# A first hand-scheduled kernel for layernorm, grouped cross-attention and a block-scaled gated FFN: five engine programs, split-float32r matmuls, and attention for the second batch pair woven into the first FFN block

A Trainium2 kernel in raw Bass, reviewed for correctness before it was run.

## The reference

~~~python
import numpy as np
import jax
import jax.numpy as jnp
def _softmax(x, axis=-1):
    return jax.nn.softmax(x, axis=axis)
def _gelu(x):
    return jax.nn.gelu(x, approximate=True)
def _silu(x):
    return jax.nn.silu(x)
def _sigmoid(x):
    return jax.nn.sigmoid(x)
def _layernorm(x, axis=-1, eps=1e-05):
    m = jnp.mean(x, axis=axis, keepdims=True)
    v = jnp.var(x, axis=axis, keepdims=True)
    return (x - m) / jnp.sqrt(v + eps)
def _scatter_add(tgt, idx, src, axis=0):
    return tgt.at[idx].add(src)
def _segment_sum(src, seg, n):
    return jax.ops.segment_sum(src, seg, n)
kernel_name = 'mk_xattn_ffn_d1_seqx_r8_5beb38'
def setup_inputs(seed: int=0):
    np.random.seed(seed)
    _w = jnp.asarray
    def _rec_inputs():
        import jax
        import jax.numpy as jnp
        _rk = jax.random.key(seed)
        x = -0.0003929 + 0.9999 * jax.random.normal(jax.random.fold_in(_rk, 1), (4, 256, 512), jnp.float32)
        _lenS = 256 - jax.random.randint(jax.random.fold_in(_rk, 7), (4,), 0, max(1, 256 // 4) + 1, jnp.int32)
        _lenS2 = 64 - jax.random.randint(jax.random.fold_in(_rk, 8), (4,), 0, max(1, 64 // 4) + 1, jnp.int32)
        _ctx_1024P = jax.random.normal(jax.random.fold_in(_rk, 11), (4, 16, 128), jnp.float32)
        _ctx_1024c = jax.random.dirichlet(jax.random.fold_in(_rk, 511), 0.3 * jnp.ones((16,), jnp.float32), (4, 64))
        _ctx_1024t = jnp.einsum('bsk,bkd->bsd', _ctx_1024c, _ctx_1024P)
        _ctx_1024t = _ctx_1024t * jax.lax.rsqrt(jnp.mean(jnp.square(_ctx_1024t)) + 1e-12) * 0.953939
        ctx_1024 = -1.39393e-06 + 0.999914 * (_ctx_1024t + 0.3 * jax.random.normal(jax.random.fold_in(_rk, 611), (4, 64, 128), jnp.float32))
        _validS = jnp.arange(256)[None, :] < _lenS[:, None]
        _validS2 = jnp.arange(64)[None, :] < _lenS2[:, None]
        _causal = jnp.tril(jnp.ones((256, 256), dtype=bool))
        mask_SxS2_ff0 = jnp.where(jnp.ones((256, 64), dtype=bool), 0.0, -1000000000.0).astype(jnp.float32)
        return (x, ctx_1024, mask_SxS2_ff0)
    x, ctx_1024, mask_SxS2_ff0 = _rec_inputs()
    def _L0_xattn_setup():
        import math
        import jax, jax.numpy as jnp
        import numpy as np
        N_HEADS = 32
        N_KV_HEADS = 8
        N_REP = N_HEADS // N_KV_HEADS
        HEAD_DIM = 512 // N_HEADS
        key = jax.random.key(seed)
        kq, kk, kv = jax.random.split(key, 3)
        B, S, T = (2, 256, 256)
        q = jax.random.normal(kq, (B, S, N_HEADS * HEAD_DIM), dtype=jnp.float32)
        k = jax.random.normal(kk, (B, T, N_KV_HEADS * HEAD_DIM), dtype=jnp.float32)
        v = jax.random.normal(kv, (B, T, N_KV_HEADS * HEAD_DIM), dtype=jnp.float32)
        mask = jnp.zeros((S, T), dtype=jnp.float32)
        return {'q': q, 'k': k, 'v': v, 'start_pos': 0, 'mask': mask}
    _L0_xattn_all = _L0_xattn_setup()
    _L0_xattn_in = {k: v for k, v in _L0_xattn_all.items() if k in ()}
    del _L0_xattn_all
    def _L0_ffn_setup():
        import jax, jax.numpy as jnp
        import numpy as np
        BS = 128
        FP8_MAX = 448.0
        def act_quant(x):
            T, K = x.shape
            xb = x.reshape(T, K // BS, BS)
            amax = jnp.max(jnp.abs(xb), axis=-1)
            scale = amax / FP8_MAX + 1e-12
            xq = (xb / scale[:, :, None]).reshape(T, K)
            return (xq, scale)
        def linear_dsv3(x, wq, w_scale):
            T, K = x.shape
            N = wq.shape[0]
            xq, xs = act_quant(x)
            xdq = (xq.reshape(T, K // BS, BS) * xs[:, :, None]).reshape(T, K)
            wdq = (wq.reshape(N // BS, BS, K // BS, BS) * w_scale[:, None, :, None]).reshape(N, K)
            return xdq @ wdq.T
        key = jax.random.key(seed)
        ks = jax.random.split(key, 4)
        DIM, INTER = (512, 1792)
        def make_qweight(k, n, m):
            w = jax.random.normal(k, (n, m), dtype=jnp.float32) * 0.02
            wb = w.reshape(n // BS, BS, m // BS, BS)
            amax = jnp.max(jnp.abs(wb), axis=(1, 3))
            scale = amax / FP8_MAX + 1e-12
            wq = (wb / scale[:, None, :, None]).reshape(n, m)
            return (wq, scale)
        x = jax.random.normal(ks[0], (2, 128, DIM), dtype=jnp.float32)
        w1, w1_scale = make_qweight(ks[1], INTER, DIM)
        w3, w3_scale = make_qweight(ks[2], INTER, DIM)
        w2, w2_scale = make_qweight(ks[3], DIM, INTER)
        return {'x': x, 'w1': w1, 'w1_scale': w1_scale, 'w3': w3, 'w3_scale': w3_scale, 'w2': w2, 'w2_scale': w2_scale}
    _L0_ffn_all = _L0_ffn_setup()
    _L0_ffn_in = {k: v for k, v in _L0_ffn_all.items() if k in ('w1', 'w1_scale', 'w3', 'w3_scale', 'w2', 'w2_scale')}
    del _L0_ffn_all
    return {'x': x, 'ctx_1024': ctx_1024, 'mask_SxS2_ff0': mask_SxS2_ff0, 'L0_ffn_w1': _L0_ffn_in['w1'], 'L0_ffn_w1_scale': _L0_ffn_in['w1_scale'], 'L0_ffn_w3': _L0_ffn_in['w3'], 'L0_ffn_w3_scale': _L0_ffn_in['w3_scale'], 'L0_ffn_w2': _L0_ffn_in['w2'], 'L0_ffn_w2_scale': _L0_ffn_in['w2_scale']}
def reference(x, ctx_1024, mask_SxS2_ff0, L0_ffn_w1, L0_ffn_w1_scale, L0_ffn_w3, L0_ffn_w3_scale, L0_ffn_w2, L0_ffn_w2_scale):
    import jax
    import jax.numpy as jnp
    def _L0_xattn_ref(q, k, v, start_pos, mask):
        import math
        import jax, jax.numpy as jnp
        import numpy as np
        N_HEADS = 32
        N_KV_HEADS = 8
        N_REP = N_HEADS // N_KV_HEADS
        HEAD_DIM = 512 // N_HEADS
        b, s, _ = q.shape
        t = k.shape[1]
        xq = q.reshape(b, s, N_KV_HEADS, N_REP, HEAD_DIM)
        xk = k.reshape(b, t, N_KV_HEADS, HEAD_DIM)
        xv = v.reshape(b, t, N_KV_HEADS, HEAD_DIM)
        scores = jnp.einsum('bsgrd,btgd->bgrst', xq, xk) / math.sqrt(HEAD_DIM)
        scores = scores + mask
        probs = jax.nn.softmax(scores.astype(jnp.float32), axis=-1).astype(q.dtype)
        out = jnp.einsum('bgrst,btgd->bsgrd', probs, xv)
        return out.reshape(b, s, N_HEADS * HEAD_DIM)
    def _L0_ffn_ref(x, w1, w1_scale, w3, w3_scale, w2, w2_scale):
        import jax, jax.numpy as jnp
        import numpy as np
        BS = 128
        FP8_MAX = 448.0
        def act_quant(x):
            T, K = x.shape
            xb = x.reshape(T, K // BS, BS)
            amax = jnp.max(jnp.abs(xb), axis=-1)
            scale = amax / FP8_MAX + 1e-12
            xq = (xb / scale[:, :, None]).reshape(T, K)
            return (xq, scale)
        def linear_dsv3(x, wq, w_scale):
            T, K = x.shape
            N = wq.shape[0]
            xq, xs = act_quant(x)
            xdq = (xq.reshape(T, K // BS, BS) * xs[:, :, None]).reshape(T, K)
            wdq = (wq.reshape(N // BS, BS, K // BS, BS) * w_scale[:, None, :, None]).reshape(N, K)
            return xdq @ wdq.T
        B, S, D = x.shape
        xf = x.reshape(-1, D)
        g = linear_dsv3(xf, w1, w1_scale)
        u = linear_dsv3(xf, w3, w3_scale)
        h = jax.nn.silu(g) * u
        y = linear_dsv3(h, w2, w2_scale)
        return y.reshape(B, S, D)
    x = x + _L0_xattn_ref(_layernorm(x, axis=-1), ctx_1024, ctx_1024, 0, mask_SxS2_ff0)
    x = x + _L0_ffn_ref(_layernorm(x, axis=-1), L0_ffn_w1, L0_ffn_w1_scale, L0_ffn_w3, L0_ffn_w3_scale, L0_ffn_w2, L0_ffn_w2_scale)
    return x
_drawn_inputs = setup_inputs
def setup_inputs(seed=0):
    import zlib
    import numpy as np
    out = dict(_drawn_inputs(seed))
    spreads = {'mask_SxS2_ff0': (0.0, 0.649)}
    factors = {'L0_ffn_w1_scale': 8.0, 'L0_ffn_w3_scale': 8.0, 'L0_ffn_w2_scale': 8.0}
    for name, (base, spread) in spreads.items():
        noise = np.random.default_rng([zlib.crc32(name.encode()), seed]).standard_normal(out[name].shape)
        drawn = base * np.exp(spread * noise) if base else spread * noise
        out[name] = jnp.asarray(drawn.astype(out[name].dtype))
    for name, factor in factors.items():
        out[name] = (out[name] * factor).astype(out[name].dtype)
    return out
~~~

## The kernel

A first version; none has passed the check yet.

The kernel computes both residual layers in one launch, with features on partitions and tokens along the free axis. The operands of the large products are split into high and low float32r parts, so a few fast passes give nearly fp32 accuracy. Attention for batches 0 and 1 runs first; attention for batches 2 and 3 is then spread over the 21 slots of each half of the first FFN block, so that TensorE stays busy. Weights stream through a three-slot staging buffer and a seven-slot ring. All ordering is by hand-counted semaphores, with register loops of two trips.

~~~python
from contextlib import ExitStack
import numpy as np
import concourse.bass as bass
from concourse import mybir
F32 = mybir.dt.float32
F32R = mybir.dt.float32r
I32 = mybir.dt.int32
ALU = mybir.AluOpType
ACT = mybir.ActivationFunctionType
AX = mybir.AxisListType
P = 128
B, S, T, D, INTER = 4, 256, 64, 512, 1792
OCTS = D // P
GROUPS = 8
HALVES = T // 32
TB = S // 32
BLOCK = 2 * S
CHUNKS = INTER // P
STEPS = CHUNKS // 2
SLOTS = 3 * STEPS
UNITS = 3 * CHUNKS
RING = 7
STAGE = 3
AHEAD = 3
SEEDS = 3
EPS = 1e-5
RSQRT_MAGIC = float(0x5F3759DF)
FRONT = [5 + 3 * g // 2 for g in range(GROUPS)]
def group_in(slot, shift):
    return FRONT.index(slot - shift) if slot - shift in FRONT else None
def build(nc, xq, xr, kd, vd, mask, sel, scales, w1, w3, w2, out):
    with ExitStack() as ctx:
        def sb(name, shape, dt=F32):
            return ctx.enter_context(nc.sbuf_tensor(name, shape, dt))
        def sem(name):
            return ctx.enter_context(nc.semaphore(name))
        x_q = sb("x_q", [P, OCTS, S])
        res = [sb(f"res{k}", [P, OCTS, BLOCK]) for k in range(2)]
        xn_hi = [sb(f"xn_hi{k}", [P, OCTS, BLOCK], F32R) for k in range(2)]
        xn_lo = [sb(f"xn_lo{k}", [P, OCTS, BLOCK], F32R) for k in range(2)]
        q_split = sb("q_split", [P, 2, OCTS, S], F32R)
        k_raw = sb("k_raw", [P, GROUPS * HALVES, P])
        v_raw = sb("v_raw", [P, GROUPS * HALVES, P])
        k_hi = sb("k_hi", [P, GROUPS * HALVES, P], F32R)
        k_lo = sb("k_lo", [P, GROUPS * HALVES, P], F32R)
        v_hi = sb("v_hi", [P, GROUPS * HALVES, P], F32R)
        v_lo = sb("v_lo", [P, GROUPS * HALVES, P], F32R)
        mask_raw = sb("mask_raw", [P, S])
        mask_split = sb("mask_split", [P, S], F32R)
        sel_raw = sb("sel_raw", [P, HALVES, P])
        sel_r = sb("sel_r", [P, HALVES, P], F32R)
        ones = sb("ones", [P, P])
        zeros = sb("zeros", [P, BLOCK], mybir.dt.bfloat16)
        fsum = sb("fsum", [P, 2, S])
        fsum1 = sb("fsum1", [P, S])
        xc = [sb(f"xc{k}", [P, OCTS, S]) for k in range(2)]
        xsq = sb("xsq", [P, OCTS, S])
        var8 = sb("var8", [P, TB])
        shifted = sb("shifted", [P, TB], I32)
        rs8 = sb("rs8", [P, TB])
        newton = sb("newton", [P, TB])
        rstd = sb("rstd", [P, S])
        max16 = sb("max16", [P, HALVES, TB])
        max8 = sb("max8", [P, TB])
        max_rows = sb("max_rows", [P, S])
        shifted_s = sb("shifted_s", [P, 2, HALVES, S])
        e = sb("e", [P, 2, HALVES, S])
        e_hi = sb("e_hi", [P, 2, HALVES, S], F32R)
        e_lo = sb("e_lo", [P, 2, HALVES, S], F32R)
        sum16 = sb("sum16", [P, 2, HALVES, TB])
        sum8 = sb("sum8", [P, 2, 2, TB])
        inv8 = sb("inv8", [P, 2, TB])
        inv_rows = sb("inv_rows", [P, S])
        att = sb("att", [P, S])
        w_raw = sb("w_raw", [P, STAGE, 4, P])
        w_hi = sb("w_hi", [P, RING, 4, P], F32R)
        w_lo = sb("w_lo", [P, RING, 4, P], F32R)
        scl = sb("scl", [P, CHUNKS + 1, 3, 4])
        th = sb("th", [P, BLOCK])
        tg = sb("tg", [P, BLOCK])
        h = sb("h", [P, 2, BLOCK])
        h_hi = sb("h_hi", [P, 2, BLOCK], F32R)
        h_lo = sb("h_lo", [P, 2, BLOCK], F32R)
        bank = [ctx.enter_context(nc.psum_tensor(f"bank{k}", [P, BLOCK], F32)) for k in range(8)]
        y_ps, g_ps, u_ps = bank[0:4], bank[4], bank[5]
        mean_ps = bank[7][:, S:2 * S]
        s_banks = {True: [bank[6], g_ps], False: [bank[6], bank[6]]}
        a_banks = {True: [bank[7], u_ps], False: [bank[7], bank[7]]}
        in_const = sem("in_const")
        in_xq = sem("in_xq")
        in_xr = [sem(f"in_xr{k}") for k in range(2)]
        in_k = sem("in_k")
        in_v = sem("in_v")
        in_w = [sem(f"in_w{k}") for k in range(STAGE)]
        out_done = sem("out_done")
        const_set = sem("const_set")
        const_act = sem("const_act")
        mask_done = sem("mask_done")
        scl_done = sem("scl_done")
        dve_link = sem("dve_link")
        ln_sum = sem("ln_sum")
        ln_stat = sem("ln_stat")
        ln_xc = sem("ln_xc")
        ln_sq = sem("ln_sq")
        ln_xn = sem("ln_xn")
        q_hi_done = sem("q_hi_done")
        q_lo_done = sem("q_lo_done")
        k_hi_done = sem("k_hi_done")
        k_lo_done = sem("k_lo_done")
        v_hi_done = sem("v_hi_done")
        v_lo_done = sem("v_lo_done")
        s_done = sem("s_done")
        s_taken = sem("s_taken")
        e_done = sem("e_done")
        e_hi_done = sem("e_hi_done")
        e_lo_done = sem("e_lo_done")
        e_summed = sem("e_summed")
        pv_done = sem("pv_done")
        a_taken = sem("a_taken")
        res_done = sem("res_done")
        xn_hi_done = sem("xn_hi_done")
        xn_lo_done = sem("xn_lo_done")
        wd_done = sem("wd_done")
        w_hi_done = sem("w_hi_done")
        w_lo_done = sem("w_lo_done")
        g_done = sem("g_done")
        u_done = sem("u_done")
        y_step = sem("y_step")
        th_done = sem("th_done")
        tg_done = sem("tg_done")
        h_done = sem("h_done")
        h_hi_done = sem("h_hi_done")
        h_lo_done = sem("h_lo_done")
        y_taken = sem("y_taken")
        GU0, Y0 = 1, 2
        LINKS_LN = 1 + 1 + 4 + 3 * SEEDS + 1 + 1
        LINKS = 2 * LINKS_LN + GROUPS * 4 + OCTS * 2
        def chunk(blk, i, j):
            return CHUNKS * blk + STEPS * i + j
        def unit_ahead(blk, i, slot):
            u = UNITS * blk + SLOTS * i + slot + AHEAD
            return u, not (isinstance(u, int) and u >= 2 * UNITS)
        block = ctx.enter_context(nc.Block())
        @block.sync
        def _(sp):
            def load_query(b):
                if b > 0:
                    sp.wait_ge(ln_xc, 2 * b - 1)
                sp.dma_start(x_q[:, :, :], xq[b, :, :, :]).then_inc(in_xq, 16)
            def load_keys_values(b):
                if b > 0:
                    sp.wait_ge(k_lo_done, b)
                sp.dma_start(k_raw[:, :, :], kd[b, :, :, :]).then_inc(in_k, 16)
                if b > 0:
                    sp.wait_ge(v_lo_done, b)
                sp.dma_start(v_raw[:, :, :], vd[b, :, :, :]).then_inc(in_v, 16)
            def load_residual(b):
                sp.dma_start(res[b // 2][:, :, (b % 2) * S:(b % 2 + 1) * S], xr[b, :, :, :])\
                  .then_inc(in_xr[b // 2], 16)
            def load_unit(u):
                n, kind = u % UNITS // 3, u % 3
                if u >= STAGE:
                    sp.wait_ge(w_lo_done, u - STAGE + 1)
                sp.dma_start(w_raw[:, u % STAGE, :, :], [w1, w3, w2][kind][n, :, :, :])\
                  .then_inc(in_w[u % STAGE], 16)
            def store_block(blk):
                for o in range(OCTS):
                    sp.wait_ge(y_taken, OCTS * blk + o + 1)
                    sp.dma_start(out[blk, :, o, :], res[blk][:, o, :]).then_inc(out_done, 16)
            load_query(0)
            load_keys_values(0)
            sp.dma_start(mask_raw[:, :], mask).then_inc(in_const, 16)
            sp.dma_start(sel_raw[:, :, :], sel).then_inc(in_const, 16)
            sp.dma_start(scl[:, :, :, :], scales).then_inc(in_const, 16)
            load_residual(0)
            load_residual(1)
            for u in range(AHEAD):
                load_unit(u)
            load_query(1)
            load_keys_values(1)
            load_residual(2)
            load_residual(3)
            load_query(2)
            load_keys_values(2)
            for u in range(AHEAD, 2 * UNITS):
                load_unit(u)
                if u == SLOTS:
                    load_query(3)
                    load_keys_values(3)
                if u == UNITS + 2 * STAGE:
                    store_block(0)
            store_block(1)
            sp.wait_ge(out_done, 16 * 2 * OCTS)
        @block.tensor
        def _(pe):
            def stat(count):
                pe.wait_ge(ln_sum, count)
                pe.matmul(mean_ps, ones[:, :], fsum1[:, :], start=True, stop=True).then_inc(ln_stat, 1)
            def scores(b, g, two):
                n = GROUPS * b + g
                if g == 0:
                    pe.wait_ge(k_hi_done, b + 1)
                    pe.wait_ge(k_lo_done, b + 1)
                    pe.wait_ge(q_hi_done, b + 1)
                pe.wait_ge(q_lo_done, n + 1)
                if g >= (2 if two else 1):
                    pe.wait_ge(s_taken, n - (1 if two else 0))
                dst = s_banks[two][g % 2]
                q = q_split[:, g % 2, g // 2, :]
                for half in range(HALVES):
                    d, k = dst[:, half * S:(half + 1) * S], HALVES * g + half
                    pe.matmul(d, sel_r[:, half, :], mask_split[:, :], start=True, stop=False)
                    pe.matmul(d, k_hi[:, k, :], q, start=False, stop=False)
                    last = pe.matmul(d, k_lo[:, k, :], q, start=False, stop=True)
                last.then_inc(s_done, 1)
            def values(b, g, two):
                n, o = GROUPS * b + g, g // 2
                if g == 0:
                    pe.wait_ge(v_hi_done, b + 1)
                    pe.wait_ge(v_lo_done, b + 1)
                if g % 2 == 0 and o >= (2 if two else 1):
                    pe.wait_ge(a_taken, OCTS * b + o - (1 if two else 0))
                pe.wait_ge(e_hi_done, n + 1)
                pe.wait_ge(e_lo_done, n + 1)
                d = a_banks[two][o % 2][:, 0:S]
                for half in range(HALVES):
                    k = HALVES * g + half
                    hi, lo = e_hi[:, g % 2, half, :], e_lo[:, g % 2, half, :]
                    pe.matmul(d, v_hi[:, k, :], hi, start=(g % 2 == 0 and half == 0), stop=False)
                    pe.matmul(d, v_hi[:, k, :], lo, start=False, stop=False)
                    last = pe.matmul(d, v_lo[:, k, :], hi, start=False, stop=(g % 2 == 1 and half == HALVES - 1))
                last.then_inc(pv_done, 1)
            def attention(b, slot, two):
                if slot == 0:
                    stat(4 * b + 1)
                if slot == 2:
                    stat(4 * b + 2)
                g = group_in(slot, -1)
                if g is not None:
                    scores(b, g, two)
                g = group_in(slot, 2)
                if g is not None:
                    values(b, g, two)
                if slot == 18:
                    stat(4 * b + 3)
                if slot == 20:
                    stat(4 * b + 4)
            def hidden_half(blk, i, j, kind):
                n, ring = chunk(blk, i, j), (3 * j + kind) % RING
                pe.wait_ge(w_hi_done, 3 * n + kind + 1)
                pe.wait_ge(w_lo_done, 3 * n + kind + 1)
                if j > 0:
                    pe.wait_ge([tg_done, h_done][kind], n)
                dst = [g_ps, u_ps][kind]
                for o in range(OCTS):
                    hi, lo = xn_hi[blk][:, o, :], xn_lo[blk][:, o, :]
                    pe.matmul(dst[:, :], w_hi[:, ring, o, :], hi, start=(o == 0), stop=False)
                    pe.matmul(dst[:, :], w_hi[:, ring, o, :], lo, start=False, stop=False)
                    last = pe.matmul(dst[:, :], w_lo[:, ring, o, :], hi, start=False, stop=(o == OCTS - 1))
                last.then_inc([g_done, u_done][kind], 1)
            def output_step(blk, i, j):
                n, ring = chunk(blk, i, j), (3 * j + 2) % RING
                pe.wait_ge(w_hi_done, 3 * n + 3)
                pe.wait_ge(w_lo_done, 3 * n + 3)
                pe.wait_ge(h_hi_done, n + 1)
                pe.wait_ge(h_lo_done, n + 1)
                hi, lo = h_hi[:, j % 2, :], h_lo[:, j % 2, :]
                for o in range(OCTS):
                    y = y_ps[o][:, :]
                    pe.matmul(y, w_hi[:, ring, o, :], hi, start=False, stop=False, skip_group_check=True)
                    pe.matmul(y, w_hi[:, ring, o, :], lo, start=False, stop=False, skip_group_check=True)
                    last = pe.matmul(y, w_lo[:, ring, o, :], hi, start=False, stop=False, skip_group_check=True)
                last.then_inc(y_step, 1)
            def seed(blk):
                for o in range(OCTS):
                    z = pe.matmul(y_ps[o][:, :], zeros[:, 0:P], zeros[:, :], start=True, stop=True,
                                  skip_group_check=True)
                    if blk == 0:
                        z.then_inc([y_step, y_step, g_done, u_done][o], 1)
            def ffn(blk, i, attend):
                for j in range(STEPS):
                    hidden_half(blk, i, j, 0)
                    if attend:
                        attention(2 + i, 3 * j, False)
                    hidden_half(blk, i, j, 1)
                    if attend:
                        attention(2 + i, 3 * j + 1, False)
                    if j > 0:
                        output_step(blk, i, j - 1)
                    if attend:
                        attention(2 + i, 3 * j + 2, False)
                output_step(blk, i, STEPS - 1)
            pe.wait_ge(const_set, 2)
            pe.wait_ge(const_act, 2)
            pe.wait_ge(mask_done, 1)
            with pe.Fori(0, 2) as b:
                for slot in range(SLOTS):
                    attention(b, slot, True)
            pe.wait_ge(xn_hi_done, 2)
            pe.wait_ge(xn_lo_done, 2)
            seed(0)
            with pe.Fori(0, 2) as i:
                ffn(0, i, True)
            pe.wait_ge(xn_hi_done, 4)
            pe.wait_ge(xn_lo_done, 4)
            pe.wait_ge(y_taken, OCTS)
            seed(1)
            with pe.Fori(0, 2) as i:
                ffn(1, i, False)
        @block.vector
        def _(dve):
            def attention(b, slot, k, off, two):
                n_links = [LINKS * b + links_before(slot)]
                stream = res[k][:, :, bass.ds(off, S)]
                def link(ins):
                    n_links[0] = n_links[0] + 1
                    ins.then_inc(dve_link, 1)
                    dve.wait_ge(dve_link, n_links[0])
                def octet_sums(src):
                    link(dve.tensor_tensor(fsum[:, :, :], src[:, 0:2, :], src[:, 2:4, :], ALU.add))
                    dve.tensor_tensor(fsum1[:, :], fsum[:, 0, :], fsum[:, 1, :], ALU.add).then_inc(ln_sum, 1)
                def centre(src, which):
                    dve.wait_ge(ln_stat, 4 * b + 2 * which + 1)
                    dve.tensor_tensor(xc[which][:, :, :], src, mean_ps.unsqueeze(1).broadcast_to([P, OCTS, S]),
                                      ALU.subtract).then_inc(ln_xc, 1)
                def normalise(which, scale):
                    dve.wait_ge(ln_stat, 4 * b + 2 * which + 2)
                    link(dve.tensor_reduce(var8[:, :], mean_ps.rearrange("p (a b) -> p a b", b=32), AX.X, ALU.max,
                                           apply_transpose=True))
                    link(dve.tensor_scalar(var8[:, :], var8[:, :], EPS, None, ALU.add))
                    link(dve.tensor_scalar(shifted[:, :], var8[:, :].bitcast(I32), 1, None, ALU.logical_shift_right))
                    link(dve.tensor_scalar(rs8[:, :].bitcast(I32), shifted[:, :], -1.0, RSQRT_MAGIC,
                                           ALU.mult, ALU.add))
                    for _ in range(SEEDS):
                        link(dve.scalar_tensor_tensor(out=newton[:, :], in0=rs8[:, :], scalar=-0.5, in1=rs8[:, :],
                                                      op0=ALU.mult, op1=ALU.mult))
                        link(dve.tensor_tensor(newton[:, :], newton[:, :], var8[:, :], ALU.mult))
                        link(dve.scalar_tensor_tensor(out=rs8[:, :], in0=newton[:, :], scalar=1.5, in1=rs8[:, :],
                                                      op0=ALU.add, op1=ALU.mult))
                    link(dve.tensor_scalar(rs8[:, :], rs8[:, :], scale, None, ALU.mult))
                    link(dve.transpose(rstd[:, :].rearrange("p (a b) -> p a b", b=32),
                                       rs8[:, :].unsqueeze(2).broadcast_to([P, TB, 32])))
                    dve.tensor_tensor(xc[which][:, :, :], xc[which][:, :, :],
                                      rstd[:, :].unsqueeze(1).broadcast_to([P, OCTS, S]), ALU.mult).then_inc(ln_xn, 1)
                def front(g):
                    s = s_banks[two][g % 2][:, :]
                    dve.wait_ge(s_done, GROUPS * b + g + 1)
                    link(dve.tensor_reduce(max16[:, :, :].rearrange("p h j -> p (h j)"),
                                           s.rearrange("p (a b) -> p a b", b=32), AX.X, ALU.max,
                                           apply_transpose=True))
                    link(dve.tensor_tensor(max8[:, :], max16[:, 0, :], max16[:, 1, :], ALU.max))
                    link(dve.transpose(max_rows[:, :].rearrange("p (a b) -> p a b", b=32),
                                       max8[:, :].unsqueeze(2).broadcast_to([P, TB, 32])))
                    dve.tensor_tensor(shifted_s[:, g % 2, :, :], s.rearrange("p (h s) -> p h s", h=HALVES),
                                      max_rows[:, :].unsqueeze(1).broadcast_to([P, HALVES, S]),
                                      ALU.subtract).then_inc(s_taken, 1)
                def back(g):
                    dve.wait_ge(e_done, GROUPS * b + g + 1)
                    link(dve.tensor_reduce(sum16[:, g % 2, :, :].rearrange("p h j -> p (h j)"),
                                           e[:, g % 2, :, :].rearrange("p h (a b) -> p (h a) b", b=32), AX.X, ALU.add,
                                           apply_transpose=True))
                    dve.tensor_tensor(sum8[:, g // 2 % 2, g % 2, :], sum16[:, g % 2, 0, :], sum16[:, g % 2, 1, :], ALU.add).then_inc(e_summed, 1)
                def octet(o):
                    dve.wait_ge(e_summed, GROUPS * b + 2 * o + 2)
                    link(dve.reciprocal(inv8[:, :, :].rearrange("p g j -> p (g j)"),
                                        sum8[:, o % 2, :, :].rearrange("p g j -> p (g j)")))
                    link(dve.transpose(inv_rows[:, :].rearrange("p (a g b) -> p a g b", g=2, b=16),
                                       inv8[:, :, :].rearrange("p g j -> p j g").unsqueeze(3)
                                       .broadcast_to([P, TB, 2, 16])))
                    dve.wait_ge(pv_done, GROUPS * b + 2 * o + 2)
                    dve.tensor_tensor(att[:, :], a_banks[two][o % 2][:, 0:S], inv_rows[:, :],
                                      ALU.mult).then_inc(a_taken, 1)
                    dve.wait_ge(a_taken, OCTS * b + o + 1)
                    dve.tensor_tensor(res[k][:, o, bass.ds(off, S)], res[k][:, o, bass.ds(off, S)], att[:, :],
                                      ALU.add).then_inc(res_done, 1)
                if slot == 0:
                    dve.wait_ge(in_xq, 16 * b + 16)
                    octet_sums(x_q[:, :, :])
                if slot == 1:
                    centre(x_q[:, :, :], 0)
                if slot == 2:
                    dve.wait_ge(ln_sq, 2 * b + 1)
                    octet_sums(xsq[:, :, :])
                if slot == 3:
                    normalise(0, 0.25)
                g = group_in(slot, 0)
                if g is not None:
                    front(g)
                g = group_in(slot, 1)
                if g is not None:
                    back(g)
                g = group_in(slot, 3)
                if g is not None and g % 2 == 1:
                    octet(g // 2)
                if slot == 18:
                    dve.wait_ge(res_done, OCTS * b + OCTS)
                    octet_sums(stream)
                if slot == 19:
                    centre(stream, 1)
                    dve.wait_ge(ln_sq, 2 * b + 2)
                    octet_sums(xsq[:, :, :])
                if slot == 20:
                    normalise(1, 1.0)
            def links_before(slot):
                n = 0
                for s in range(slot):
                    n += {0: 1, 2: 1, 3: LINKS_LN - 2, 18: 1, 19: 1, 20: LINKS_LN - 2}.get(s, 0)
                    n += 3 * (group_in(s, 0) is not None) + (group_in(s, 1) is not None)
                    n += 2 * ((group_in(s, 3) or 0) % 2)
                return n
            def dequantise(blk, i, slot):
                u, there = unit_ahead(blk, i, slot)
                if not there:
                    return
                n, kind = (STEPS * i + (slot + AHEAD) // 3), slot % 3
                if isinstance(n, int):
                    n = n % CHUNKS if n > CHUNKS else n
                w = w_raw[:, slot % STAGE, :, :]
                dve.wait_ge(in_w[slot % STAGE], 16 * (UNITS // STAGE * blk + SLOTS // STAGE * i
                                                      + (slot + AHEAD) // STAGE + 1))
                dve.tensor_tensor(w, w, scl[:, bass.ds(n, 1), kind, :].rearrange("p a o -> p (a o)")
                                  .unsqueeze(2).broadcast_to([P, 4, P]), ALU.mult).then_inc(wd_done, 1)
            def gate(n):
                dve.wait_ge(th_done, n + 1)
                dve.scalar_tensor_tensor(out=tg[:, :], in0=th[:, :], scalar=1.0, in1=g_ps[:, :],
                                         op0=ALU.add, op1=ALU.mult).then_inc(tg_done, 1)
            def hidden(n, j):
                dve.wait_ge(u_done, n + 1 + GU0)
                dve.wait_ge(tg_done, n + 1)
                dve.tensor_tensor(h[:, j % 2, :], tg[:, :], u_ps[:, :], ALU.mult).then_inc(h_done, 1)
            def ffn(blk, i, attend):
                for j in range(STEPS):
                    n = chunk(blk, i, j)
                    for third in range(3):
                        slot = 3 * j + third
                        dequantise(blk, i, slot)
                        if third == 0:
                            gate(n)
                        if third == 1:
                            hidden(n, j)
                        if attend:
                            attention(2 + i, slot, 1, S * i, False)
            def output(blk):
                dve.wait_ge(y_step, CHUNKS * (blk + 1) + Y0)
                for o in range(OCTS):
                    dve.tensor_tensor(res[blk][:, o, :], y_ps[o][:, :], res[blk][:, o, :],
                                      ALU.add).then_inc(y_taken, 1)
            dve.wait_ge(in_const, 48)
            dve.wait_ge(const_act, 2)
            dve.tensor_tensor(mask_split[T:P, :], mask_raw[T:P, :], mask_split[T:P, :],
                              ALU.subtract).then_inc(mask_done, 1)
            dve.tensor_scalar(scl[:, :, 2, :], scl[:, :, 2, :], 0.5, None, ALU.mult).then_inc(scl_done, 1)
            dve.wait_ge(in_xr[0], 32)
            with dve.Fori(0, 2) as b:
                for slot in range(SLOTS):
                    attention(b, slot, 0, S * b, True)
            dve.wait_ge(scl_done, 1)
            for u in range(AHEAD):
                dequantise(0, -1, SLOTS - AHEAD + u)
            dve.wait_ge(in_xr[1], 32)
            with dve.Fori(0, 2) as i:
                ffn(0, i, True)
            output(0)
            for i in range(2):
                ffn(1, i, False)
            output(1)
        @block.scalar
        def _(act):
            def attention(b, slot, k, off):
                if slot == 0:
                    act.wait_ge(in_k, 16 * b + 16)
                    act.activation(k_hi[:, :, :], k_raw[:, :, :], ACT.Copy).then_inc(k_hi_done, 1)
                if slot == 1:
                    act.wait_ge(ln_xc, 2 * b + 1)
                    act.activation(xsq[:, :, :], xc[0][:, :, :], ACT.Square).then_inc(ln_sq, 1)
                    act.wait_ge(in_v, 16 * b + 16)
                    act.activation(v_hi[:, :, :], v_raw[:, :, :], ACT.Copy).then_inc(v_hi_done, 1)
                if slot == 3:
                    act.wait_ge(ln_xn, 2 * b + 1)
                    act.activation(q_split[0:64, 0, :, :], xc[0][0:64, :, :], ACT.Copy)
                    act.activation(q_split[64:P, 1, :, :], xc[0][64:P, :, :], ACT.Copy).then_inc(q_hi_done, 1)
                g = group_in(slot, 0)
                if g is not None:
                    n = GROUPS * b + g
                    act.wait_ge(s_taken, n + 1)
                    if g >= 2:
                        act.wait_ge(e_lo_done, n - 1)
                    act.activation(e[:, g % 2, :, :], shifted_s[:, g % 2, :, :], ACT.Exp).then_inc(e_done, 1)
                    act.wait_ge(e_done, n + 1)
                    if g >= 2:
                        act.wait_ge(pv_done, n - 1)
                    act.activation(e_hi[:, g % 2, :, :], e[:, g % 2, :, :], ACT.Copy).then_inc(e_hi_done, 1)
                if slot == 19:
                    act.wait_ge(ln_xc, 2 * b + 2)
                    act.activation(xsq[:, :, :], xc[1][:, :, :], ACT.Square).then_inc(ln_sq, 1)
                if slot == 20:
                    act.wait_ge(ln_xn, 2 * b + 2)
                    act.activation(xn_hi[k][:, :, bass.ds(off, S)], xc[1][:, :, :], ACT.Copy).then_inc(xn_hi_done, 1)
            def split_unit(blk, i, slot):
                u, there = unit_ahead(blk, i, slot)
                if not there:
                    return
                n, kind = chunk(blk, i, 0) + (slot + AHEAD - RING) // 3, (slot + AHEAD - RING) % 3
                if not isinstance(i, int) or blk > 0:
                    act.wait_ge([g_done, u_done, y_step][kind], n + 1 + [GU0, GU0, Y0][kind])
                act.wait_ge(wd_done, u + 1)
                act.activation(w_hi[:, (slot + AHEAD) % RING, :, :], w_raw[:, slot % STAGE, :, :],
                               ACT.Copy).then_inc(w_hi_done, 1)
            def ffn(blk, i, attend):
                for j in range(STEPS):
                    n = chunk(blk, i, j)
                    for third in range(3):
                        slot = 3 * j + third
                        if third == 0:
                            act.wait_ge(g_done, n + 1 + GU0)
                            act.activation(th[:, :], g_ps[:, :], ACT.Tanh, scale=0.5).then_inc(th_done, 1)
                        if third == 2:
                            act.wait_ge(h_done, n + 1)
                            act.activation(h_hi[:, j % 2, :], h[:, j % 2, :], ACT.Copy).then_inc(h_hi_done, 1)
                        split_unit(blk, i, slot)
                        if attend:
                            attention(2 + i, slot, 1, S * i)
            act.wait_ge(in_const, 48)
            act.activation(sel_r[:, :, :], sel_raw[:, :, :], ACT.Copy).then_inc(const_act, 1)
            act.activation(mask_split[:, :], mask_raw[:, :], ACT.Copy).then_inc(const_act, 1)
            with act.Fori(0, 2) as b:
                for slot in range(SLOTS):
                    attention(b, slot, 0, S * b)
            for u in range(AHEAD):
                split_unit(0, -1, SLOTS - AHEAD + u)
            with act.Fori(0, 2) as i:
                ffn(0, i, True)
            for i in range(2):
                ffn(1, i, False)
        @block.gpsimd
        def _(pool):
            def low(dst, whole, high):
                return pool.tensor_tensor(dst, whole, high.bitcast(F32), ALU.subtract)
            def attention(b, slot, k, off, own_last):
                if slot == 0:
                    pool.wait_ge(k_hi_done, b + 1)
                    low(k_lo[:, :, :], k_raw[:, :, :], k_hi[:, :, :]).then_inc(k_lo_done, 1)
                if slot == 3:
                    pool.wait_ge(*own_last)
                    pool.wait_ge(q_hi_done, b + 1)
                    for g in range(GROUPS):
                        if g > 0:
                            pool.wait_ge(q_lo_done, GROUPS * b + g)
                        own = slice(64 * (g % 2), 64 * (g % 2) + 64)
                        other = slice(64 - 64 * (g % 2), P - 64 * (g % 2))
                        low(q_split[other, g % 2, g // 2, :], xc[0][own, g // 2, :],
                            q_split[own, g % 2, g // 2, :]).then_inc(q_lo_done, 1)
                    pool.wait_ge(q_lo_done, GROUPS * b + GROUPS)
                if slot == 4:
                    pool.wait_ge(v_hi_done, b + 1)
                    low(v_lo[:, :, :], v_raw[:, :, :], v_hi[:, :, :]).then_inc(v_lo_done, 1)
                g = group_in(slot, 0)
                if g is not None:
                    pool.wait_ge(e_hi_done, GROUPS * b + g + 1)
                    low(e_lo[:, g % 2, :, :], e[:, g % 2, :, :], e_hi[:, g % 2, :, :]).then_inc(e_lo_done, 1)
                if slot == 20:
                    pool.wait_ge(xn_hi_done, b + 1)
                    low(xn_lo[k][:, :, bass.ds(off, S)], xc[1][:, :, :],
                        xn_hi[k][:, :, bass.ds(off, S)]).then_inc(xn_lo_done, 1)
            def split_unit(blk, i, slot):
                u, there = unit_ahead(blk, i, slot)
                if not there:
                    return
                pool.wait_ge(w_hi_done, u + 1)
                low(w_lo[:, (slot + AHEAD) % RING, :, :], w_raw[:, slot % STAGE, :, :],
                    w_hi[:, (slot + AHEAD) % RING, :, :]).then_inc(w_lo_done, 1)
            def ffn(blk, i, attend):
                for j in range(STEPS):
                    n = chunk(blk, i, j)
                    for third in range(3):
                        slot = 3 * j + third
                        if third == 2:
                            pool.wait_ge(h_hi_done, n + 1)
                            low(h_lo[:, j % 2, :], h[:, j % 2, :], h_hi[:, j % 2, :]).then_inc(h_lo_done, 1)
                        split_unit(blk, i, slot)
                        if attend:
                            attention(2 + i, slot, 1, S * i, (w_lo_done, unit_ahead(blk, i, slot)[0] + 1))
            pool.memset(ones[:, :], 1.0 / D).then_inc(const_set, 1)
            pool.memset(zeros[:, :], 0.0).then_inc(const_set, 1)
            with pool.Fori(0, 2) as b:
                for slot in range(SLOTS):
                    attention(b, slot, 0, S * b, (k_lo_done, b + 1))
            for u in range(AHEAD):
                split_unit(0, -1, SLOTS - AHEAD + u)
            with pool.Fori(0, 2) as i:
                ffn(0, i, True)
            for i in range(2):
                ffn(1, i, False)
def kernel(x, ctx_1024, mask_SxS2_ff0, L0_ffn_w1, L0_ffn_w1_scale, L0_ffn_w3, L0_ffn_w3_scale,
           L0_ffn_w2, L0_ffn_w2_scale):
    import concourse.bacc as bacc
    from concourse.bass_utils import run_bass_kernel_spmd
    x6 = np.asarray(x).reshape(B, S, OCTS, 2, 4, 16)
    c = np.asarray(ctx_1024).reshape(B, HALVES, 32, GROUPS, 16)
    kd = np.zeros((B, 2, 4, 16, GROUPS, HALVES, 4, 32), np.float32)
    vd = np.zeros((B, 4, 32, GROUPS // 2, 2, HALVES, 4, 2, 16), np.float32)
    ck = c.transpose(0, 4, 3, 1, 2)
    cv = c.transpose(0, 2, 3, 1, 4).reshape(B, 32, GROUPS // 2, 2, HALVES, 16)
    for r in range(4):
        for two in range(2):
            kd[:, two, r, :, :, :, r, :] = ck
            vd[:, r, :, :, two, :, r, two, :] = cv[:, :, :, two]
    mask_t = np.asarray(mask_SxS2_ff0).T
    sel = np.zeros((2, T, HALVES, 4, 32), np.float32)
    for t in range(T):
        sel[:, t, t // 32, :, t % 32] = 1.0
    def up_weights(w):
        w = np.asarray(w).reshape(CHUNKS, P, OCTS, 2, 4, 16)
        return w.transpose(0, 4, 3, 5, 2, 1).reshape(CHUNKS, P, OCTS, P)
    w2 = np.asarray(L0_ffn_w2).reshape(OCTS, 2, 4, 16, CHUNKS, P).transpose(4, 5, 0, 2, 1, 3)
    scales = np.stack([np.asarray(L0_ffn_w1_scale), np.asarray(L0_ffn_w3_scale),
                       np.asarray(L0_ffn_w2_scale).T], axis=1)
    scales = np.concatenate([scales, scales[:1]], axis=0)
    arrays = {
        "xq": x6.transpose(0, 3, 4, 5, 2, 1).reshape(B, P, OCTS, S),
        "xr": x6.transpose(0, 4, 3, 5, 2, 1).reshape(B, P, OCTS, S),
        "kd": kd.reshape(B, P, GROUPS * HALVES, P),
        "vd": vd.reshape(B, P, GROUPS * HALVES, P),
        "mask": np.concatenate([mask_t, mask_t], axis=0),
        "sel": sel.reshape(P, HALVES, P),
        "scales": np.broadcast_to(scales, (P,) + scales.shape),
        "w1": up_weights(L0_ffn_w1),
        "w3": up_weights(L0_ffn_w3),
        "w2": w2.reshape(CHUNKS, P, OCTS, P),
    }
    arrays = {name: np.ascontiguousarray(a) for name, a in arrays.items()}
    nc = bacc.Bacc("TRN2", target_bir_lowering=False, num_devices=1)
    args = {name: nc.dram_tensor(f"{name}_dram", a.shape, F32, kind="ExternalInput").ap()
            for name, a in arrays.items()}
    args["out"] = nc.dram_tensor("out_dram", (2, P, OCTS, BLOCK), F32, kind="ExternalOutput").ap()
    build(nc, **args)
    r = run_bass_kernel_spmd(nc, [{f"{name}_dram": a for name, a in arrays.items()}], core_ids=[0])
    got = r.results[0]["out_dram"].reshape(2, 4, 2, 16, OCTS, 2, S)
    return np.ascontiguousarray(got.transpose(0, 5, 6, 4, 2, 1, 3).reshape(B, S, D))
~~~

## The check

The check is the build for the chip, then a run in the instruction-level simulator with its race detector on. The run must end, and the outputs must be finite and agree with the reference within bounds. The ways it can end:

A. it passes
B. a data race: two accesses to the same memory (SBUF, PSUM or DRAM) that nothing orders, a PSUM bank conflict among them
C. a semaphore race: a wait that different increments can meet, or an increment or clear that is not ordered with a wait and can change what the wait sees
D. deadlock or hang: instructions wait on each other for ever, whether the build finds the cycle, the simulator stops, or the run times out
E. NaN or inf turns up in an output or on the way
F. wrong values: finite, but they differ from the reference by more than the check allows
G. a read of memory that was never written or still holds another tile's data, or an access out of bounds
H. the build refuses the kernel: no space, an operand or instruction that the hardware rules do not allow, or a check of the builder such as low-precision accumulation
I. the chip stops the program with an error

## The review, before the run

**Space.** The SBUF tensors sum to about 204,500 bytes per partition. The Trainium skill's SBUF page leaves about 208 KiB usable, so they fit. PSUM uses exactly eight banks.

**DVE chain counts.** `normalise` makes 4+9+1+1 = 15 links, which is `LINKS_LN - 2`. Each `octet_sums` adds one. Per batch that is 34 + 8·4 + 4·2 = 74 = `LINKS`, and `links_before` follows the same slots. Every DVE read of a DVE result has a link or a wait (`a_taken`, `res_done`, `e_summed`, `tg_done`, `scl_done`, and `ln_sq` for `xc`).

**Bank 7.** `mean_ps` shares it with the value accumulator. `stat` runs in slots 0, 2, 18 and 20, and `values` in slots 7 to 17, so no `start=True` lands inside an open group. In slot 18 of the woven phase `octet(3)` reads the bank (for batches 0 and 1 the last to read it is `octet(2)` in slot 15) before `octet_sums(stream)` raises `ln_sum`, which `stat` awaits. No collision.

**Banks 4 to 6.** With two score banks, `scores` waits `s_taken >= n-1`; with one, `>= n`. Both match group g−2 or g−1. The FFN takes over `g_ps` and `u_ps` only after `xn_hi_done >= 2`, which follows every DVE read of them. `hidden_half` skips its wait at j=0, but the preceding `output_step(blk, i, STEPS - 1)` waited on `h_hi_done`, so `tg` and `h` were finished.

**h parity.** j=6 and the next j=0 both use buffer 0. `hidden` at j=0 needs `u_done`, and TensorE issues that matmul after the last `output_step`, which waited for `h_hi_done` and `h_lo_done`. Safe.

**Weight ring.** Unit u reuses slot u−7. At slot 0, (0−4)//3 = −2 with kind 2 gives `y_step >= 1`; slot 3 gives `>= 2`. The seed increments satisfy both. Slot 4 gives `g_done >= 2`, which is chunk 0. 21 and 42 are multiples of 7 and of 3, so ring and stage indices carry across loops. The `in_w` targets equal 16·(u//3+1). Each stage has its own semaphore, and its next DMA waits on `w_lo_done`. Scale index 14 exists through the appended row.

**Attention buffers.** `e` is overwritten only after `e_lo_done`, and after `back(g-2)`, which precedes `front(g)` on DVE. `e_hi` waits on `pv_done`. `k_hi` is rewritten after `s_taken` of group 7. `v_hi` is rewritten after `ln_xc` of the next batch, behind `octet(3)`. `xc`, `xsq`, `fsum1` and `q_split` close transitively.

**Deadlock.** In the woven phase, front(0) in DVE slot 5 needs TensorE slot 4, scores(1) in slot 5 needs front(0), and values(2) in slot 10 needs octet(0) in slot 9. All point backwards. On SP, the batch 3 loads after unit 21 wait for `ln_xc >= 5`, `k_lo_done >= 3` and `v_lo_done >= 3`, all reached by slot 4 of batch 2. `store_block(0)` follows unit 48, whose load already implies `output(0)`. `y_step` totals 16, then 30, as `output` expects.

**Layout and uninitialised reads.** Queries use (two, r, d) with high and low in opposite halves against duplicated keys. Values come out as (r, two, d), matching `xr`, `up_weights` and w2. The 16-wide broadcast in the `inv_rows` transpose gives each `two` its own reciprocal. All four quarters of `q_split` are written before use. The final transpose restores o, two, r, d.

**Numerics.** The 0.25 in `rstd` is 1/sqrt(16). (1+tanh(g/2))·g with halved w2 scales is SiLU. Three Newton steps cover the coarse integer seed. y accumulates without `start`, but the zero matmul with `start=True` sets the bits over whole banks, as the skill's PSUM page requires. No DVE instruction has two PSUM inputs.

**Least trust.** Operand legality is what the code alone cannot settle. The mask subtraction reads `mask_split[T:P, :]` as float32r without the bitcast that `low` uses. The `inv_rows` transpose takes 4-D operands ending in 16. The pool `low` on `q_split` moves data between partition halves. `scl[:, bass.ds(n, 1), kind, :]` merges a size-1 dynamic dimension. None breaks a rule stated in the skill.

A 0.63, B 0.08, C 0.04, D 0.04, E 0.01, F 0.06, G 0.03, H 0.10, I 0.01

Forecast: A.

## The result

The version passed the check.

## Why

The run settles that the kernel builds, ends, shows no reported race and agrees with the reference. The reasons below are read from the code. No earlier try or run with a part left out is shown, so each "would" is not run.

**Seed increments and offsets.** `seed(0)` raises `y_step` twice, `g_done` once and `u_done` once through `z.then_inc([y_step, y_step, g_done, u_done][o], 1)`. ScalarE's `split_unit` in the register loop has to wait even for ring slots 3 to 6, which nothing has used yet.
- On the first trip, slots 0, 1, 2 and 3 ask for `y_step >= 1`, `g_done >= 1`, `u_done >= 1` and `y_step >= 2`. The four seed increments meet exactly these.
- `GU0, Y0 = 1, 2` shift all other waits on these semaphores by the same amounts.
- With `GU0` at 0, the tanh of chunk 0 would be released by the seed, before its matmuls.
- With the seed increments gone and the offsets kept, ScalarE's first tanh would wait for `g_done` 2. TensorE's chunk 1 gate matmul, later in its program, waits for `tg_done` 1, which needs that tanh. That would hang.

**Y banks between blocks.** `output(0)` reads all four on VectorE, and `seed(1)` overwrites them on TensorE. The direct order is `pe.wait_ge(y_taken, OCTS)`. The `xn_hi_done` and `xn_lo_done` waits beside it cover the normalised input of the second block and do not order the y banks. Without the `y_taken` line, TensorE could write a bank while VectorE reads it.

**Accumulation into y.** Every `output_step` matmul has `start=False`. The zero matmul covers 128 partitions and 512 columns with `start=True`. By the Trainium skill's PSUM page it clears the bits of that region and sets them on what it writes, so later matmuls add to zero.

**Bank 7.** `mean_ps` and the value accumulator share it. `stat` runs in slots 0, 2, 18 and 20, and `values` in 7, 8, 10, 11, 13, 14, 16 and 17, so no `start=True` falls inside an open group. VectorE's earlier reads of the bank precede the `ln_sum` increment that `stat` awaits. A `stat` between two `values` calls of an octet held in bank 7 would clear the written bits, and the partial sum would be overwritten.

**Weight staging and ring.** Unit u reloads stage u mod 3 after `sp.wait_ge(w_lo_done, u - STAGE + 1)`. The low split itself waits for the high split, which waits for VectorE's in-place scaling through `wd_done`, so one semaphore covers every user of the stage. Ring reuse waits for the consumer of unit u−7; for unit 45 that is unit 38, chunk 12 of w2, hence `y_step >= 15`. Since 21 is divisible by 7 and by 3, the static indices stay true on each trip. A ring of 8 with the same static indexing would misplace units after the first trip.

**VectorE chain.** One batch makes 34 + 32 + 8 = 74 links, equal to `LINKS`. A constant one too large would leave the second trip waiting for an increment that never comes. One too small would let its links pass early.

**Woven attention.** With one score bank, `scores` of group g waits for `s_taken` of group g−1. For example, TensorE's slot 5 needs VectorE's `front(0)`, which needs TensorE's slot 4. The dependency points backwards, so it closes no cycle.

**Numerics.** 0.25 is 1/sqrt(16), and the halved w2 scales absorb the factor in (1+tanh(g/2))·g. Each large product keeps high·high, high·low and low·high.

Not settled: how close the outputs come to the bounds, how much margin three Newton steps leave, and which waits are redundant.

## On a chip

No run on a chip is shown. A simulator pass leaves open whether float32r rounding, the float-to-int seed and the Exp and Tanh tables give the same accuracy on silicon; the skill's ScalarE page reports measured exp errors of up to 165 ULP. Ordering between GpSimd instructions rests on the code's own waits, such as `pool.wait_ge(q_lo_done, GROUPS * b + g)`, although the subtractions that this one separates touch disjoint parts of `q_split`.

## The review in hindsight

The forecast was right. The step that decided it was counting instead of trusting. The review matched 74 links to `LINKS`, worked the ring waits to `y_step >= 1` and `>= 2` with the seed increments, and followed most reused buffers to a wait; for `xc`, `xsq`, `fsum1` and `q_split` it asserted a transitive chain without showing it. The space figure was also sound: the tensors come to 204,528 bytes.

There is one real gap. The review checks that `y_step` "totals 16, then 30, as `output` expects", but never says what keeps `seed(1)` off the y banks while `output(0)` reads them. The line is `pe.wait_ge(y_taken, OCTS)`, and the conclusion depended on it.

A smaller one: it says `e` is "overwritten only after `e_lo_done`", but that wait exists only for `g >= 2`. For the first two groups of each batch after the first, the order comes through the `pv_done` wait in the previous batch's `octet(3)`.

The four operand-legality doubts (the mask read without a bitcast, the `inv_rows` transpose, the cross-partition `low`, the dynamic scale index) could not be closed from the code. The 0.10 on H was a fair way to hold them, and the build accepted all four.

## What to carry to other kernels

In a kernel with register loops and hand-counted semaphores, work the first trip's wait values with numbers, and check that any priming increments match the offsets used everywhere else. Where PSUM banks carry one accumulation after another, look for the wait between the last read of the old result and the matmul that restarts the bank. Where two uses share a bank, list their slots: by the skill's PSUM page a `first_mm` matmul clears the written bits of the whole 2 KiB bank on the quadrants it writes, whatever columns it touches.
